# A change to a kernel

A Trainium2 kernel in Tile for eight cores. Each change is traced through the code before it is run; then its result is given, and at the end why.

## The inputs

From the reference program:

~~~python
kernel_name = 'mk_adaln_ffn_d2_seqx_r8_968af3'
~~~

The reference program's inputs, by name, type and shape, before any split over the cores:

~~~text
x: bfloat16 [32, 128, 128]
cond_512: bfloat16 [32, 64]
L0_cond_weight: bfloat16 [128, 128]
L0_cond_bias: bfloat16 [128]
L0_cond_affine_w: bfloat16 [128, 64]
L0_cond_affine_b: bfloat16 [128]
L0_ffn_Wg: bfloat16 [128, 8]
L0_ffn_W1: bfloat16 [8, 128, 176]
L0_ffn_W2: bfloat16 [8, 128, 176]
L0_ffn_W3: bfloat16 [8, 176, 128]
L0_ffn_Ws1: bfloat16 [128, 352]
L0_ffn_Ws2: bfloat16 [128, 352]
L0_ffn_Ws3: bfloat16 [352, 128]
L1_cond_down_project: bfloat16 [128, 32]
L1_cond_down_gamma: bfloat16 [64, 32]
L1_cond_down_beta: bfloat16 [64, 32]
L1_cond_up_project: bfloat16 [32, 128]
L1_cond_up_gamma: bfloat16 [64, 128]
L1_cond_up_beta: bfloat16 [64, 128]
L1_ffn_ln1_g: bfloat16 [128]
L1_ffn_ln1_b: bfloat16 [128]
L1_ffn_w_qkv: bfloat16 [128, 384]
L1_ffn_b_qkv: bfloat16 [384]
L1_ffn_w_o: bfloat16 [128, 128]
L1_ffn_b_o: bfloat16 [128]
L1_ffn_ln2_g: bfloat16 [128]
L1_ffn_ln2_b: bfloat16 [128]
L1_ffn_gate_w: bfloat16 [128, 8]
L1_ffn_gate_b: bfloat16 [8]
L1_ffn_W1: bfloat16 [8, 128, 512]
L1_ffn_b1: bfloat16 [8, 512]
L1_ffn_W2: bfloat16 [8, 512, 128]
L1_ffn_b2: bfloat16 [8, 128]
~~~

## The kernel

This version passes the check below.

~~~python
import functools
import numpy as np
import ml_dtypes
from contextlib import ExitStack
from concourse import bass, mybir
from concourse.libnrt import (TRN2_NUM_CORES_PER_NODE, PhysicalAddress, get_dma_mask_from_physical,
                              logical_to_physical_core_id)
F32 = mybir.dt.float32
BF16 = mybir.dt.bfloat16
ALU = mybir.AluOpType
ACT = mybir.ActivationFunctionType
AX = mybir.AxisListType
ALL = ("core_a", "core_b", "hbm")
def input_shard_spec():
    return {"x": (ALL, None, None), "cond_512": (ALL, None)}
def _const_table():
    p = np.arange(128)
    ident = np.eye(128, dtype=np.float32)
    fold = np.eye(128, dtype=np.float32)
    fold[127, :] = -1.0
    ejc = np.stack([np.where(p % 32 == 8 * j, -1.0, 0.0) for j in range(4)], axis=1)
    mask = np.stack([((p % 32) // 8 == j).astype(np.float32) for j in range(4)], axis=1)
    sel = np.zeros((128, 128), np.float32)
    for e in range(8):
        sel[e, 16 * e:16 * e + 16] = 1.0 / 16.0
    return (ident.astype(ml_dtypes.bfloat16),
            np.concatenate([fold, ejc, mask, sel], axis=1).astype(ml_dtypes.bfloat16))
@functools.cache
def _phys(node_id_4):
    return [logical_to_physical_core_id(lg, node_id_4, trn_type="TRN2") for lg in range(TRN2_NUM_CORES_PER_NODE)]
def send_to_first(tc, cc, sem, every, mine):
    for arm in tc.SwitchCoreId([mybir.EngineType.Pool]):
        rank = arm.logical % 8
        phys = _phys(arm.node_id_4)
        first = (arm.logical - rank) % TRN2_NUM_CORES_PER_NODE
        dst = phys[first]
        pa = PhysicalAddress.from_phys(dst)
        cc.remote_dma(every[:, rank, :], mine, remote_sem=sem, pid=pa.pnc, routing_id=pa.rid,
                      dma_engine_mask=get_dma_mask_from_physical(phys[first + rank], dst))
        if rank == 0:
            total = sum(get_dma_mask_from_physical(phys[first + r], dst).bit_count() for r in range(8))
            cc.wait_inc(sem, total, acquire=[every])
def after(tc, inst, prev):
    tc.add_manual_dep(inst.ins, prev.ins.name,
                      mybir.DependencyInfo(mybir.DependencyClass.NoSync, mybir.DependencyReason.DATA),
                      reason="queue order")
def drain(*gens):
    for g in gens:
        for _ in g:
            pass
def weave(a, b, na=1, nb=1):
    live = [a, b]
    while live:
        for g, n in ((a, na), (b, nb)):
            if g in live:
                for _ in range(n):
                    if next(g, StopIteration) is StopIteration:
                        live.remove(g)
                        break
def kernel(tc, ins, outs):
    nc = tc.nc
    V, S, G, T, Y = nc.vector, nc.scalar, nc.gpsimd, nc.tensor, nc.sync
    out = outs[0]
    itab, ctab = [nc.inline_tensor(a, name=n) for a, n in zip(_const_table(), ("itab", "ctab"))]
    with ExitStack() as es:
        P1 = es.enter_context(tc.tile_pool(name="persist", bufs=1))
        W = es.enter_context(tc.tile_pool(name="work", bufs=2))
        H3 = es.enter_context(tc.tile_pool(name="hid", bufs=5))
        PM = es.enter_context(tc.tile_pool(name="psm", bufs=6, space=bass.MemoryType.PSUM))
        PC = es.enter_context(tc.tile_pool(name="psacc", bufs=1, space=bass.MemoryType.PSUM))
        def pt(name, shape, dt=BF16):
            return P1.tile(shape, dt, name=name)
        def wt(name, shape, dt=BF16):
            return W.tile(shape, dt, name=name, tag=name)
        def psm(shape, dt=F32):
            return PM.tile(list(shape), dt, name="m", tag="m")
        def row(name):
            return ins[name].rearrange("(o c) -> o c", o=1)
        def col(name):
            return ins[name].rearrange("(c o) -> c o", o=1)
        accs = [PC.tile([128, 256], F32, name=f"acc{h}") for h in range(2)]
        identt = pt("identt", [128, 128])
        consts = pt("consts", [128, 264])
        cond = pt("cond", [4, 64])
        aw = pt("aw", [128, 64])
        wc = pt("wc", [128, 128])
        xtok = pt("xtok", [128, 4, 128])
        cA = pt("cA", [128, 2])
        cB = pt("cB", [128, 8])
        wg = pt("wg", [128, 8])
        ws1 = pt("ws1", [128, 384])
        ws2 = pt("ws2", [128, 384])
        ws3 = pt("ws3", [128, 3, 128])
        w1a = pt("w1a", [128, 8, 176])
        w2a = pt("w2a", [128, 8, 176])
        w3 = pt("w3", [128, 11, 128])
        dp = pt("dp", [128, 32])
        up = pt("up", [32, 128])
        everyA = pt("everyA", [128, 8, 256])
        everyB = [pt(f"everyB{s}", [128, 8, 128]) for s in range(2)]
        gb = pt("gb", [128, 320])
        wqkv = pt("wqkv", [128, 384])
        wo = pt("wo", [128, 128])
        bo_row = pt("bo_row", [1, 128])
        condT = pt("condT", [128, 4])
        wu = pt("wu", [128, 4, 128])
        bor = pt("bor", [128, 128])
        ones1 = pt("ones1", [128, 128])
        acts = [pt(f"act{h}", [128, 256]) for h in range(2)]
        gw = pt("gw", [128, 8])
        grow = pt("grow", [128, 8])
        m1 = pt("m1", [128, 8, 512])
        m2 = pt("m2", [128, 32, 128])
        b2 = pt("b2", [8, 128])
        Y.dma_start(out=cond[:], in_=ins["cond_512"][:, :])
        S.dma_start(out=aw[:], in_=ins["L0_cond_affine_w"][:, :])
        Y.dma_start(out=identt[:], in_=itab[:, :])
        S.dma_start(out=wc[:], in_=ins["L0_cond_weight"][:, :])
        G.dma_start(out=cA[:, 0:1], in_=col("L0_cond_affine_b"))
        G.dma_start(out=cA[:, 1:2], in_=col("L0_cond_bias"))
        xv = ins["x"].rearrange("s l c -> l s c")
        for h in range(2):
            Y.dma_start(out=xtok[:, 2 * h:2 * h + 2, :], in_=xv[:, 2 * h:2 * h + 2, :])
        Y.dma_start(out=ws1[:, 0:352], in_=ins["L0_ffn_Ws1"][:, :])
        Y.dma_start(out=ws2[:, 0:352], in_=ins["L0_ffn_Ws2"][:, :])
        for h in range(2):
            for w, n in ((w1a, "L0_ffn_W1"), (w2a, "L0_ffn_W2")):
                Y.dma_start(out=w[:, 4 * h:4 * h + 4, :], in_=ins[n][4 * h:4 * h + 4].rearrange("e c h -> c e h"))
        G.dma_start(out=wg[:], in_=ins["L0_ffn_Wg"][:, :])
        G.dma_start(out=gb[0:64, 0:32], in_=ins["L1_cond_down_gamma"][:, :])
        G.dma_start(out=gb[0:64, 32:64], in_=ins["L1_cond_down_beta"][:, :])
        G.dma_start(out=gb[0:64, 64:192], in_=ins["L1_cond_up_gamma"][:, :])
        for i, n in enumerate(["L1_ffn_ln1_g", "L1_ffn_ln1_b", "L1_ffn_ln2_g", "L1_ffn_ln2_b"]):
            Y.dma_start(out=cB[:, i:i + 1], in_=col(n))
        Y.dma_start(out=ws3[:, 0:2, :], in_=ins["L0_ffn_Ws3"][0:256, :].rearrange("(c p) k -> p c k", p=128))
        Y.dma_start(out=ws3[0:96, 2, :], in_=ins["L0_ffn_Ws3"][256:352, :])
        Y.dma_start(out=w3[:], in_=ins["L0_ffn_W3"].rearrange("e h k -> (e h) k").rearrange("(p c) k -> p c k", c=11))
        Y.dma_start(out=consts[:], in_=ctab[:, :])
        Y.dma_start(out=cB[:, 4:7], in_=ins["L1_ffn_b_qkv"].rearrange("(k c) -> c k", k=3))
        Y.dma_start(out=wqkv[:], in_=ins["L1_ffn_w_qkv"][:, :])
        Y.dma_start(out=wo[:], in_=ins["L1_ffn_w_o"][:, :])
        ident = identt[:]
        fold = consts[:, 0:128]
        ejc = consts[:, 128:132]
        sel8 = consts[0:8, 136:264]
        zeros = pt("zeros", [128, 128])
        V.memset(zeros[:], 0.0)
        warm = pt("warm", [128, 2], F32)
        S.activation(warm[:], zeros[:, 0:2], ACT.Silu)
        nhalf = pt("nhalf", [128, 4], F32)
        V.memset(nhalf[:], -0.5)
        V.memset(condT[64:128, :], 0.0)
        V.memset(ones1[:], 0.0)
        V.memset(ones1[0:1, :], 1.0)
        V.memset(ws1[:, 352:384], 0.0)
        V.memset(ws2[:, 352:384], 0.0)
        V.memset(ws3[96:128, 2, :], 0.0)
        V.memset(gb[64:128, :], 0.0)
        V.memset(grow[:], 0.0)
        V.memset(bor[:], 0.0)
        V.memset(wu[:], 0.0)
        for t in acts:
            V.memset(t[:], 0.0)
        with tc.high_priority(offset=-3000):
            for _ in range(36):
                T.matmul(accs[0][:, 0:128], zeros[:], zeros[:], start=True, stop=True)
        tr_ps = psm([128, 2, 128], BF16)
        T.transpose(tr_ps[0:64, 1, 0:4], cond[:], ident[0:4, 0:4])
        T.transpose(tr_ps[0:64, 0, :], aw[:], ident)
        wc_ps = psm([128, 128], BF16)
        T.transpose(wc_ps[:], wc[:], ident)
        awT = pt("awT", [64, 128])
        wT = pt("wT", [128, 128])
        wT2 = pt("wT2", [128, 128])
        V.tensor_copy(condT[0:64, :], tr_ps[0:64, 1, 0:4])
        V.tensor_copy(awT[:], tr_ps[0:64, 0, :])
        S.activation(wT2[:], wc_ps[:], ACT.Square)
        cAf = pt("cAf", [128, 2], F32)
        V.tensor_copy(cAf[:], cA[:])
        st_ps = psm([128, 8])
        T.matmul(st_ps[:, 0:4], awT[:], condT[0:64, :], start=True, stop=True)
        sT = pt("sT", [128, 4], F32)
        V.tensor_scalar(sT[:], st_ps[:, 0:4], 0.125, cAf[:, 0:1], ALU.mult, ALU.add)
        s2 = pt("s2", [128, 4])
        V.tensor_tensor(s2[:], sT[:], sT[:], ALU.mult)
        V.tensor_copy(wT[:], wc_ps[:])
        d_ps = psm([128, 8])
        T.matmul(d_ps[:, 0:4], wT2[:], s2[:], start=True, stop=True)
        dd = pt("dd", [128, 4], F32)
        V.tensor_scalar(dd[:], d_ps[:, 0:4], 1e-8, None, ALU.add)
        dco = pt("dco", [128, 4], F32)
        for h in range(2):
            dpow = G.tensor_tensor(dco[:, 2 * h:2 * h + 2], dd[:, 2 * h:2 * h + 2], nhalf[:, 0:2], ALU.pow)
        for e in (everyA, *everyB):
            after(tc, G.memset(e[:], 0.0), dpow)
        G.dma_start(out=gb[0:64, 192:320], in_=ins["L1_cond_up_beta"][:, :])
        G.dma_start(out=dp[:], in_=ins["L1_cond_down_project"][:, :])
        G.dma_start(out=up[:], in_=ins["L1_cond_up_project"][:, :])
        Y.dma_start(out=m1[:], in_=ins["L1_ffn_W1"].rearrange("e c h -> c e h"))
        Y.dma_start(out=b2[:], in_=ins["L1_ffn_b2"][:, :])
        Y.dma_start(out=bo_row[:], in_=row("L1_ffn_b_o"))
        Y.dma_start(out=gw[:], in_=ins["L1_ffn_gate_w"][:, :])
        Y.dma_start(out=grow[0:1, :], in_=row("L1_ffn_gate_b"))
        for h in range(2):
            Y.dma_start(out=m2[:, 16 * h:16 * h + 16, :],
                        in_=ins["L1_ffn_W2"][4 * h:4 * h + 4].rearrange("e f k -> (e f) k").rearrange("(c p) k -> p c k", p=128))
        weff = pt("weff", [128, 4, 128])
        for b in range(4):
            V.tensor_scalar(weff[:, b, :], wT[:], sT[:, b:b + 1], None, ALU.mult)
        xT = pt("xT", [128, 512])
        yf = pt("yf", [128, 512], F32)
        yT = pt("yT", [128, 512])
        for h in range(2):
            hs = slice(h * 256, h * 256 + 256)
            x_ps = psm([128, 256], BF16)
            for t in range(2):
                T.transpose(x_ps[:, t * 128:(t + 1) * 128], xtok[:, 2 * h + t, :], ident)
            S.copy(xT[:, hs], x_ps[:])
        for h in range(2):
            hs = slice(h * 256, h * 256 + 256)
            y_ps = psm([128, 256])
            for t in range(2):
                b = 2 * h + t
                sl = slice(b * 128, (b + 1) * 128)
                T.matmul(y_ps[:, t * 128:(t + 1) * 128], weff[:, b, :], xT[:, sl], start=True, stop=True)
            for t in range(2):
                b = 2 * h + t
                sl = slice(b * 128, (b + 1) * 128)
                if t == 0:
                    V.tensor_scalar(yf[:, sl], y_ps[:, 0:128], dco[:, b:b + 1], cAf[:, 1:2], ALU.mult, ALU.add)
                else:
                    yact = S.activation(yf[:, sl], y_ps[:, 128:256], ACT.Identity, bias=cAf[:, 1:2],
                                        scale=dco[:, b:b + 1])
            ylast = V.tensor_scalar(yT[:, hs], yf[:, hs], 256.0, -256.0, ALU.min, ALU.max)
        w1p = pt("w1p", [128, 11, 128])
        w2p = pt("w2p", [128, 11, 128])
        def permute(h):
            for eng, dst, src, prev in ((S.copy, w1p, w1a, yact), (V.tensor_copy, w2p, w2a, ylast)):
                inst = eng(dst[:, :, 64 * h:64 * h + 64],
                           src[:].rearrange("q e h -> q (e h)").rearrange("q (p c) -> q c p", c=11)[:, :, 64 * h:64 * h + 64])
                if h == 1 or dst is w2p:
                    after(tc, inst, prev)
        wd = pt("wd", [128, 4, 32])
        zb = pt("zb", [128, 128])
        m1p = pt("m1p", [128, 8, 512])
        cBf = pt("cBf", [128, 8], F32)
        maskf = pt("maskf", [128, 4], F32)
        foldg = pt("foldg", [128, 128])
        g1c, b1c, g2c, b2c, bqc, bkc, bvc = [cBf[:, i:i + 1] for i in range(7)]
        def cond1():
            after(tc, G.tensor_copy(cBf[:, 0:7], cB[:, 0:7]), dpow)
            after(tc, G.tensor_copy(maskf[:], consts[:, 132:136]), dpow)
            dn_ps = psm([128, 4, 64])
            for b in range(4):
                T.matmul(dn_ps[:, b, :], condT[:, b:b + 1].broadcast_to([128, 128]), gb[:, 0:64], start=True, stop=True)
            dn = pt("dn", [128, 4, 64], F32)
            S.copy(dn[:], dn_ps[:])
            wdt = pt("wdt", [128, 4, 32], F32)
            G.tensor_tensor(wdt[:], dn[:, :, 0:32], dp[:].unsqueeze(1).broadcast_to([128, 4, 32]), ALU.mult)
            G.tensor_tensor(wd[:], wdt[:], dn[:, :, 32:64], ALU.add)
            yield
            us = pt("us", [32, 4, 256], F32)
            wut = pt("wut", [32, 4, 128], F32)
            for q in range(2):
                up_ps = psm([32, 2, 256])
                for i in range(2):
                    b = 2 * q + i
                    T.matmul(up_ps[:, i, :], condT[:, b:b + 1].broadcast_to([128, 32]), gb[:, 64:320], start=True, stop=True)
                bs = slice(2 * q, 2 * q + 2)
                S.copy(us[:, bs, :], up_ps[:])
                G.tensor_tensor(wut[:, bs, :], us[:, bs, 0:128], up[:].unsqueeze(1).broadcast_to([32, 2, 128]), ALU.mult)
                G.tensor_tensor(wu[0:32, bs, :], wut[:, bs, :], us[:, bs, 128:256], ALU.add)
                yield
        def fold1():
            after(tc, G.tensor_scalar(foldg[:], fold, g2c, None, ALU.mult), dpow)
            G.tensor_copy(foldg[:, 127:128], cB[:, 3:4])
            for e2 in range(4):
                f_ps = [psm([128, 512]) for _ in range(2)]
                for i in range(2):
                    T.matmul(f_ps[i][:], foldg[:], m1[:, 2 * e2 + i, :], start=True, stop=True)
                for i in range(2):
                    S.copy(m1p[:, 2 * e2 + i, :], f_ps[i][:])
                yield
            G.dma_start(out=m1p[127:128, :, :].rearrange("o e f -> o (e f)"),
                        in_=ins["L1_ffn_b1"].rearrange("e f -> (e f)").rearrange("(o f) -> o f", o=1), accum_op=ALU.add)
            z_ps = psm([128, 128])
            T.matmul(z_ps[:], sel8, b2[:], start=True, stop=True)
            S.copy(zb[:], z_ps[:])
            yield
        vaugs, mexps, nts = [], [], []
        for h in range(2):
            va = pt(f"vaug{h}", [128, 2, 16, 9])
            G.memset(va[:, :, :, 8:9], 1.0)
            me = pt(f"mexp{h}", [128, 2, 128])
            G.memset(me[:], 0.0)
            n2 = pt(f"n2{h}", [128, 2, 128])
            n2p = pt(f"n2p{h}", [128, 2, 128])
            G.memset(n2p[:], 1.0)
            vaugs.append(va)
            mexps.append(me)
            nts.append((n2, n2p))
        def gates(src, wmat, brow, box):
            lg_ps = psm([128, 2, 8])
            for t in range(2):
                T.matmul(lg_ps[:, t, :], src[:, t * 128:(t + 1) * 128], wmat, start=True, stop=brow is None)
                if brow is not None:
                    T.matmul(lg_ps[:, t, :], ones1[:], brow, start=False, stop=True)
            lg = lg_ps
            mx = wt("mx", [128, 2, 8], F32)
            for t in range(2):
                V.max(mx[:, t, :], lg[:, t, :])
            df = wt("df", [128, 2], F32)
            V.tensor_tensor(df[:], mx[:, :, 0], mx[:, :, 1], ALU.subtract)
            th = wt("th", [128, 2], F32)
            S.activation(th[:], df[:], ACT.Tanh, scale=0.5)
            yield
            ga = wt("ga", [128, 2, 8], F32)
            gc = wt("gc", [128, 2, 8], F32)
            V.tensor_tensor(ga[:], lg[:], mx[:, :, 1:2].broadcast_to([128, 2, 8]), ALU.is_ge)
            V.tensor_tensor(gc[:], lg[:], mx[:, :, 0:1].broadcast_to([128, 2, 8]), ALU.is_ge)
            wl = wt("wl", [128, 2], F32)
            V.tensor_scalar(wl[:], th[:], -0.5, 0.5, ALU.mult, ALU.add)
            V.tensor_tensor(gc[:], gc[:], th[:].unsqueeze(2).broadcast_to([128, 2, 8]), ALU.mult)
            V.tensor_tensor(ga[:], ga[:], wl[:].unsqueeze(2).broadcast_to([128, 2, 8]), ALU.mult)
            ge = wt("ge", [128, 2, 128])
            gev = ge[:].rearrange("p t (e r) -> p t e r", r=16)
            g8 = None
            if brow is None:
                V.tensor_tensor(gev, ga[:].unsqueeze(3).broadcast_to([128, 2, 8, 16]),
                                gc[:].unsqueeze(3).broadcast_to([128, 2, 8, 16]), ALU.add)
            else:
                g8 = wt("g8", [128, 2, 8])
                V.tensor_tensor(g8[:], ga[:], gc[:], ALU.add)
                G.tensor_copy(gev, g8[:].unsqueeze(3).broadcast_to([128, 2, 8, 16]))
            g_ps = psm([128, 256], BF16)
            for t in range(2):
                T.transpose(g_ps[:, t * 128:(t + 1) * 128], ge[:, t, :], ident)
            gt = wt("G", [128, 256])
            S.copy(gt[:], g_ps[:])
            box.append((gt, g8))
            yield
        last_silu = [None]
        PAIRS = [(11, 12), (13, 0), (1, 2), (3, 4), (5, 6), (7, 8), (9, 10)]
        def ffn0(h, gbox, box):
            ts = slice(h * 256, (h + 1) * 256)
            y = yT[:, ts]
            acc = accs[h][:]
            def wts(c):
                if c < 11:
                    return w1p[:, c, :], w2p[:, c, :], w3[:, c, :]
                q = c - 11
                return ws1[:, 128 * q:128 * q + 128], ws2[:, 128 * q:128 * q + 128], ws3[:, q, :]
            def down(pair, hd):
                for i, c in enumerate(pair):
                    if c == 11:
                        T.matmul(acc, ident, xT[:, ts], start=True, stop=False, skip_group_check=True)
                    T.matmul(acc, wts(c)[2], hd[:, i, :], start=False, stop=(c == 10), skip_group_check=True)
            late = []
            def finish(pair, hd):
                i0 = 0 if pair[0] < 11 else 1
                if pair[1] < 11:
                    V.tensor_tensor(hd[:, i0:2, :], hd[:, i0:2, :],
                                    gbox[0][0][:].unsqueeze(1).broadcast_to([128, 2 - i0, 256]), ALU.mult)
                down(pair, hd)
            for k, pair in enumerate(PAIRS):
                pa = psm([128, 2, 256])
                pb = psm([128, 2, 256])
                for i, c in enumerate(pair):
                    T.matmul(pa[:, i, :], wts(c)[0], y, start=True, stop=True)
                for i, c in enumerate(pair):
                    T.matmul(pb[:, i, :], wts(c)[1], y, start=True, stop=True)
                sa = H3.tile([128, 2, 256], BF16, name="sa", tag="sa")
                hd = H3.tile([128, 2, 256], BF16, name="hd", tag="hd")
                last_silu[0] = S.activation(sa[:], pa[:], ACT.Silu)
                V.tensor_tensor(hd[:], sa[:], pb[:], ALU.mult)
                late.append((pair, hd))
                if len(late) > 2:
                    finish(*late.pop(0))
                yield
            for one in late:
                finish(*one)
            x1 = wt("x1", [128, 256])
            S.copy(x1[:], acc)
            box.append(x1)
            yield
        def stats(src, nm):
            st = wt(nm + "st", [128, 2, 6], F32)
            mv = wt(nm + "mv", [128, 2, 2], F32)
            for t in range(2):
                V.bn_stats(st[:, t, :], src[:, t, :])
            for t in range(2):
                V.bn_aggr(mv[:, t, :], st[:, t, :])
            ve = wt(nm + "ve", [128, 2], F32)
            V.tensor_scalar(ve[:], mv[:, :, 1], 1e-5, None, ALU.add)
            rs = wt(nm + "rs", [128, 2], F32)
            G.tensor_tensor(rs[:], ve[:], nhalf[:, 0:2], ALU.pow)
            return mv, rs
        SC = float(1.0 / np.sqrt(8.0))
        class Attn:
            def __init__(self, h, x1):
                self.h, self.x1 = h, x1
                self.va, self.me = vaugs[h], mexps[h]
                self.x3 = accs[h][:].rearrange("p (t c) -> p t c", t=2)
                self.PT, self.mt = {}, {}
            def pre(self):
                h, x1, va = self.h, self.x1, self.va
                dn = psm([32, 256])
                for t in range(2):
                    T.matmul(dn[:, t * 128:(t + 1) * 128], wd[:, 2 * h + t, :], x1[:, t * 128:(t + 1) * 128], start=True, stop=True)
                yield
                act = self.act = acts[h]
                S.activation(act[0:32, :], dn[:], ACT.Relu)
                x2p = psm([128, 2, 128])
                for t in range(2):
                    T.matmul(x2p[:, t, :], x1[:, t * 128:(t + 1) * 128], ident, start=(t == 0), stop=False, skip_group_check=True)
                for t in range(2):
                    T.matmul(x2p[:, t, :], act[:, t * 128:(t + 1) * 128], wu[:, 2 * h + t, :], start=False, stop=True,
                             skip_group_check=True)
                yield
                mv, rs = stats(x2p, "l1")
                yield
                x2 = x2p
                n = wt("n1", [128, 2, 128])
                for t in range(2):
                    V.tensor_scalar(n[:, t, :], x2[:, t, :], mv[:, t, 0:1], rs[:, t:t + 1], ALU.subtract, ALU.mult)
                n_ps = psm([128, 256], BF16)
                for t in range(2):
                    T.transpose(n_ps[:, t * 128:(t + 1) * 128], n[:, t, :], ident)
                hT = wt("hT", [128, 256])
                S.activation(hT[:], n_ps[:], ACT.Identity, bias=b1c, scale=g1c)
                yield
                qp = psm([128, 256])
                T.matmul(qp[:], wqkv[:, 0:128], hT[:], start=True, stop=True)
                kp = psm([128, 256])
                T.matmul(kp[:], wqkv[:, 128:256], hT[:], start=True, stop=True)
                vp = psm([128, 2, 128])
                for t in range(2):
                    T.matmul(vp[:, t, :], hT[:, t * 128:(t + 1) * 128], wqkv[:, 256:384], start=True, stop=True)
                qb = wt("qb", [128, 2, 128])
                S.activation(qb[:].rearrange("p s q -> p (s q)"), qp[:], ACT.Identity, bias=bqc)
                kb = self.kb = wt("kb", [128, 2, 128])
                S.activation(kb[:].rearrange("p s q -> p (s q)"), kp[:], ACT.Identity, bias=bkc)
                S.copy(va[:, :, :, 0:8], vp[:].rearrange("p s (h d) -> p s h d", d=8))
                qm = self.qm = wt("qm", [128, 2, 4, 128])
                for j in range(4):
                    V.tensor_scalar(qm[:, :, j, :], qb[:], maskf[:, j:j + 1], None, ALU.mult)
                yield
            def score(self, s):
                sb = [psm([128, 4, 128]) for _ in range(4)]
                for j in range(4):
                    for g in range(4):
                        r = slice(32 * g, 32 * g + 32)
                        T.matmul(sb[g][:, j, :], self.qm[r, s, j, :], self.kb[r, s, :], start=True, stop=True)
                for g in range(4):
                    V.reduce_max(self.me[:, s, :].rearrange("p (h d) -> p h d", d=8)[:, 4 * g:4 * g + 4, 0], sb[g][:],
                                 axis=AX.X)
            def maxT(self, s):
                mt_ps = psm([128, 128], BF16)
                T.transpose(mt_ps[:], self.me[:, s, :], ident)
                self.mt[s] = wt("mt", [128, 128])
                S.copy(self.mt[s][:], mt_ps[:])
                self.PT[s] = wt("PT", [128, 4, 4, 128])
            def expT(self, s):
                kb, qm, mt = self.kb, self.qm, self.mt[s]
                rr = [slice(32 * g, 32 * g + 32) for g in range(4)]
                sp = [psm([128, 4, 128]) for _ in range(4)]
                for g in range(4):
                    T.matmul(sp[g][:].rearrange("p j q -> p (j q)"), kb[rr[g], s, :],
                             qm[rr[g], s, :, :].rearrange("p j q -> p (j q)"), start=True, stop=False,
                             skip_group_check=True)
                for j in range(4):
                    for g in range(4):
                        T.matmul(sp[g][:, j, :], ejc[rr[g], j:j + 1].broadcast_to([32, 128]), mt[rr[g], :],
                                 start=False, stop=(j == 3), skip_group_check=True)
                for g in range(4):
                    e = S.activation(self.PT[s][:, g, :, :], sp[g][:], ACT.Exp, scale=SC)
                    if self.h == 0 and s == 0:
                        after(tc, e, last_silu[0])
            def value(self, s):
                PT, va = self.PT[s], self.va
                op = psm([128, 16, 9])
                for hh in range(16):
                    T.matmul(op[:, hh, :], PT[:, hh // 4, hh % 4, :], va[:, s, hh, :], start=True, stop=True)
                rc = wt("rc", [128, 16], F32)
                V.reciprocal(rc[:], op[:, :, 8])
                ob = wt("ob", [128, 16, 8])
                V.tensor_tensor(ob[:], op[:, :, 0:8], rc[:].unsqueeze(2).broadcast_to([128, 16, 8]), ALU.mult)
                yield
                ot_ps = psm([128, 128], BF16)
                T.transpose(ot_ps[:], ob[:].rearrange("p h d -> p (h d)"), ident)
                oT = wt("oT", [128, 128])
                S.copy(oT[:], ot_ps[:])
                T.matmul(self.x3[:, s, :], oT[:], wo[:], start=False, stop=(s == 1), skip_group_check=True)
                yield
            def bias(self):
                bo_ps = psm([1, 128])
                T.matmul(bo_ps[:], cB[:, 6:7], wo[:], start=True, stop=True)
                V.tensor_tensor(bor[0:1, :], bo_ps[:], bo_row[:], ALU.add)
            def resid(self):
                h, x1, x3 = self.h, self.x1, self.x3
                for t in range(2):
                    sl = slice(t * 128, (t + 1) * 128)
                    T.matmul(x3[:, t, :], x1[:, sl], ident, start=(t == 0), stop=False, skip_group_check=True)
                    T.matmul(x3[:, t, :], self.act[:, sl], wu[:, 2 * h + t, :], start=False, stop=False, skip_group_check=True)
                    T.matmul(x3[:, t, :], ones1[:], bor[:], start=False, stop=False, skip_group_check=True)
            def post(self):
                x3 = self.x3
                mv, rs = stats(x3, "l2")
                yield
                n2, n2p = nts[self.h]
                for t in range(2):
                    V.tensor_scalar(n2[:, t, :], x3[:, t, :], mv[:, t, 0:1], rs[:, t:t + 1], ALU.subtract, ALU.mult)
                G.tensor_copy(n2p[:, :, 0:127], n2[:, :, 0:127])
                n_ps = psm([128, 256], BF16)
                for t in range(2):
                    T.transpose(n_ps[:, t * 128:(t + 1) * 128], n2[:, t, :], ident)
                h2T = wt("h2T", [128, 256])
                S.activation(h2T[:], n_ps[:], ACT.Identity, bias=b2c, scale=g2c)
                p_ps = psm([128, 256], BF16)
                for t in range(2):
                    T.transpose(p_ps[:, t * 128:(t + 1) * 128], n2p[:, t, :], ident)
                self.nT = wt("nT", [128, 256])
                S.copy(self.nT[:], p_ps[:])
                yield
                gbox = []
                yield from gates(h2T, gw[:], grow[:], gbox)
                self.g1, g8 = gbox[0]
                self.xe = wt("xe", [128, 8, 256])
                for e2 in range(4):
                    gps = psm([128, 2, 256])
                    for i in range(2):
                        for t in range(2):
                            T.matmul(gps[:, i, t * 128:(t + 1) * 128],
                                     g8[:, t, 2 * e2 + i:2 * e2 + i + 1].broadcast_to([128, 128]), ident,
                                     start=True, stop=True)
                    V.tensor_tensor(self.xe[:, 2 * e2:2 * e2 + 2, :], self.nT[:].unsqueeze(1).broadcast_to([128, 2, 256]),
                                    gps[:], ALU.mult)
                    if e2 % 2:
                        yield
        def moe(h, at, mines):
            x1, g1, acc = at.x1, at.g1, at.x3
            for t in range(2):
                T.matmul(acc[:, t, :], x1[:, t * 128:(t + 1) * 128], ident, start=False, stop=False, skip_group_check=True)
            late = []
            def down(c0, hd):
                for t in range(2):
                    for i in range(2):
                        T.matmul(acc[:, t, :], hd[:, i, t * 128:(t + 1) * 128], m2[:, c0 + i, :], start=False,
                                 stop=(c0 + i == 31), skip_group_check=True)
            for e in range(8):
                xe = at.xe[:, e, :]
                for q in range(2):
                    k = 2 * e + q
                    u = psm([128, 2, 256])
                    for i in range(2):
                        c = 2 * q + i
                        T.matmul(u[:, i, :], m1p[:, e, 128 * c:128 * c + 128], xe, start=True, stop=True)
                    hd = H3.tile([128, 2, 256], BF16, name="mh", tag="mh")
                    if k % 8 in (2, 5, 7):
                        V.tensor_scalar(hd[:], u[:], 0.0, None, ALU.max)
                    else:
                        S.activation(hd[:], u[:], ACT.Relu)
                    if len(late) >= 2:
                        down(*late.pop(0))
                    late.append((4 * e + 2 * q, hd))
                yield
            for t in range(2):
                T.matmul(acc[:, t, :], g1[:, t * 128:(t + 1) * 128], zb[:], start=False, stop=False, skip_group_check=True)
            for one in late:
                down(*one)
            for t in range(2):
                if t == 0:
                    S.copy(mines[:, t, :], acc[:, t, :])
                else:
                    V.tensor_copy(mines[:, t, :], acc[:, t, :])
            yield
        mineA = pt("mineA", [128, 2, 128])
        mineB = pt("mineB", [128, 2, 128])
        ov = out.rearrange("(r q s) l c -> q s l r c", r=8, q=2)
        with tc.collective(replica_groups=[list(range(8))], shared_outs=[e[:] for e in (everyA, *everyB)], sems=3) as cc:
            g0a, g0b, x1a, x1b = [], [], [], []
            fa, fb = ffn0(0, g0a, x1a), ffn0(1, g0b, x1b)
            permute(0)
            next(fa)
            permute(1)
            ga, gb_ = gates(yT[:, 0:256], wg[:], None, g0a), gates(yT[:, 256:512], wg[:], None, g0b)
            next(ga)
            next(fa)
            drain(ga)
            next(fa)
            c1 = cond1()
            next(fa)
            next(c1)
            next(fa)
            drain(c1)
            next(fa)
            next(gb_)
            drain(fa)
            A = Attn(0, x1a[0])
            ap = A.pre()
            next(fb)
            drain(gb_)
            next(ap)
            next(fb)
            next(ap)
            next(fb)
            next(ap)
            f1 = fold1()
            next(fb)
            next(f1)
            next(ap)
            next(fb)
            next(f1)
            drain(ap)
            drain(fb)
            A.bias()
            B = Attn(1, x1b[0])
            bp = B.pre()
            A.score(0)
            next(bp)
            next(f1)
            A.maxT(0)
            next(bp)
            A.score(1)
            A.expT(0)
            next(bp)
            A.resid()
            next(bp)
            A.maxT(1)
            v = A.value(0)
            next(v)
            drain(bp)
            A.expT(1)
            drain(v)
            B.score(0)
            v = A.value(1)
            next(v)
            drain(v)
            ap = A.post()
            next(ap)
            B.maxT(0)
            B.score(1)
            next(ap)
            B.expT(0)
            next(ap)
            drain(f1)
            B.resid()
            B.maxT(1)
            next(ap)
            v = B.value(0)
            next(v)
            B.expT(1)
            drain(v)
            drain(ap)
            ma = moe(0, A, mineA)
            v = B.value(1)
            next(ma)
            next(v)
            next(ma)
            drain(v)
            weave(B.post(), ma)
            send_to_first(tc, cc, cc.sems[0], everyA[:], mineA[:].rearrange("p s c -> p (s c)"))
            ev = everyA[:].rearrange("p r (s c) -> p r s c", s=2)
            for s in range(2):
                Y.dma_start(out=ov[0, s], in_=ev[:, :, s, :])
            drain(moe(1, B, mineB))
            for s in range(2):
                send_to_first(tc, cc, cc.sems[1 + s], everyB[s][:], mineB[:, s, :])
            for s in range(2):
                (Y if s == 0 else S).dma_start(out=ov[1, s], in_=everyB[s][:])
~~~

## The check

Each version is built for the chip and then run in the instruction-level simulator with its race detector on. The run must end, and the outputs must be finite and agree with the reference within bounds. A version can fail by a data race, a semaphore race, a deadlock, NaN or inf, wrong values, a read of memory that it has not written, or a refusal by the build. The simulator fills memory that was never written with NaN and refuses most reads of bytes that still belong to an earlier tile. Tile gives a tile its slot at its first write; tiles of one tag take their slots in the order in which the code first writes them, while other ready work may be reordered; a deadlock over slots is found when the kernel is built. The race detector takes semaphore waits and drains, with what follows from them, as order. Queue order serves between TensorE's matmuls and transposes, except in the row-tile case below; on another engine it does not order a compute instruction's write after an earlier compute instruction's read, whatever the distance. It also counts as data races, when nothing orders them, two engines on one PSUM bank and 32-partition quadrant, reads included; two matmuls from different row tiles of one tiling mode into one bank and quadrant; and two Pool instructions in which different Q7 cores both read or both write the same 16 partitions, the cores being counted from each operand's start partition. A wait on an engine's compute instruction covers its earlier compute instructions. Most reads of SBUF or PSUM bytes last written under another tensor's name are refused, padding included.

## Change 1, to the kernel above

~~~diff
--- before.py
+++ after.py
@@ -44,6 +44,9 @@
     tc.add_manual_dep(inst.ins, prev.ins.name,
                       mybir.DependencyInfo(mybir.DependencyClass.NoSync, mybir.DependencyReason.DATA),
                       reason="queue order")
+def ahead(tc, g, n=150):
+    with tc.high_priority(offset=n):
+        next(g, None)
 def drain(*gens):
     for g in gens:
         for _ in g:
@@ -159,7 +162,7 @@
         V.memset(grow[:], 0.0)
         V.memset(bor[:], 0.0)
         V.memset(wu[:], 0.0)
-        for t in acts:
+        for t in (*acts, everyA, *everyB):
             V.memset(t[:], 0.0)
         with tc.high_priority(offset=-3000):
             for _ in range(36):
@@ -191,8 +194,6 @@
         dco = pt("dco", [128, 4], F32)
         for h in range(2):
             dpow = G.tensor_tensor(dco[:, 2 * h:2 * h + 2], dd[:, 2 * h:2 * h + 2], nhalf[:, 0:2], ALU.pow)
-        for e in (everyA, *everyB):
-            after(tc, G.memset(e[:], 0.0), dpow)
         G.dma_start(out=gb[0:64, 192:320], in_=ins["L1_cond_up_beta"][:, :])
         G.dma_start(out=dp[:], in_=ins["L1_cond_down_project"][:, :])
         G.dma_start(out=up[:], in_=ins["L1_cond_up_project"][:, :])
@@ -359,7 +360,8 @@
             def finish(pair, hd):
                 i0 = 0 if pair[0] < 11 else 1
                 if pair[1] < 11:
-                    V.tensor_tensor(hd[:, i0:2, :], hd[:, i0:2, :],
+                    eng = G if pair in ((1, 2), (5, 6)) else V
+                    eng.tensor_tensor(hd[:, i0:2, :], hd[:, i0:2, :],
                                     gbox[0][0][:].unsqueeze(1).broadcast_to([128, 2 - i0, 256]), ALU.mult)
                 down(pair, hd)
             for k, pair in enumerate(PAIRS):
@@ -574,6 +576,8 @@
                 else:
                     V.tensor_copy(mines[:, t, :], acc[:, t, :])
             yield
+        def hot(g):
+            ahead(tc, g)
         mineA = pt("mineA", [128, 2, 128])
         mineB = pt("mineB", [128, 2, 128])
         ov = out.rearrange("(r q s) l c -> q s l r c", r=8, q=2)
@@ -586,8 +590,8 @@
             ga, gb_ = gates(yT[:, 0:256], wg[:], None, g0a), gates(yT[:, 256:512], wg[:], None, g0b)
             next(ga)
             next(fa)
-            drain(ga)
             next(fa)
+            hot(ga)
             c1 = cond1()
             next(fa)
             next(c1)
@@ -595,23 +599,25 @@
             drain(c1)
             next(fa)
             next(gb_)
+            next(fa)
             drain(fa)
             A = Attn(0, x1a[0])
             ap = A.pre()
+            hot(ap)
             next(fb)
             drain(gb_)
-            next(ap)
+            hot(ap)
             next(fb)
-            next(ap)
             next(fb)
-            next(ap)
+            hot(ap)
             f1 = fold1()
             next(fb)
             next(f1)
-            next(ap)
+            hot(ap)
             next(fb)
             next(f1)
-            drain(ap)
+            next(fb)
+            hot(ap)
             drain(fb)
             A.bias()
             B = Attn(1, x1b[0])
@@ -637,21 +643,22 @@
             next(v)
             drain(v)
             ap = A.post()
-            next(ap)
+            hot(ap)
             B.maxT(0)
             B.score(1)
-            next(ap)
+            hot(ap)
             B.expT(0)
-            next(ap)
+            hot(ap)
             drain(f1)
             B.resid()
             B.maxT(1)
-            next(ap)
+            hot(ap)
             v = B.value(0)
             next(v)
             B.expT(1)
             drain(v)
-            drain(ap)
+            hot(ap)
+            hot(ap)
             ma = moe(0, A, mineA)
             v = B.value(1)
             next(ma)
~~~

### Trace

1. Diff, hunk by hunk.
 - `ahead`: new helper, one `next` under `tc.high_priority(offset=150)`.
 - The zeroing of `everyA`, `everyB0`, `everyB1` moves from Pool (after `dpow`) to VectorE, beside `acts`.
 - `finish`: the in-place gate multiply of `hd` goes to Pool for pairs (1,2) and (5,6).
 - `hot(g)`: wrapper over `ahead`.
 - Layer 0 order: `ga`'s second step comes after the third `next(fa)`; one explicit `next(fa)` precedes `drain(fa)`.
 - `A.pre` is stepped by `hot`, shifted against `fb`.
 - `A.post` is stepped by `hot`; the closing `drain(ap)` becomes two `hot(ap)`.
 - No shape, pool size or semaphore count changes.

2. `ahead`: does the context stay open across a yield? The `with` lives in `ahead`, not in the generator, so it closes when `next` returns. `next(g, None)` swallows exhaustion, so a surplus step would pass silently, and a missing one leaves part of the generator untraced. The counts below therefore matter.

3. Memsets: who writes `everyA` before its reads? `V.memset(t[:], 0.0)` writes all of [128, 8, 256] under the tile's own name, and `[128, 8, 128]` for each `everyB`. This precedes `tc.collective(... shared_outs=...)`, the remote writes, and the output DMAs that read on every core. The operand is bf16 in SBUF, legal on VectorE, like the `acts` memsets in the same loop.

4. Removed Pool memsets: what ordering left with them? Each carried only `after(..., dpow)`, a NoSync queue edge that no data needs. `dpow` is still assigned and still used by `cond1` and `fold1`. Can a peer's remote write now overtake the VectorE memset on the first core? The write targets a declared shared out, and the memset stands in that tile's access history before the collective opens. Tile derives its waits from that history, whatever the engine. The ready signal's own code is not printed, and no printed line ties it to Pool's queue.

5. Pool multiply: are the operands legal? `hd` comes from `H3` (SBUF, bf16) and `gbox[0][0]` is `gt` from `W` (SBUF, bf16). GpSimd cannot touch PSUM, as the Trainium skill states under PSUM; neither operand is there. Both pairs give `i0 = 0`, so the shape is [128, 2, 256], with `gt` broadcast in the middle dim as `dp` already is on Pool in `cond1`. The names `G` and `eng` are not shadowed: `wt("G", ...)` is only a tag string.

6. Order around that multiply. VectorE writes `hd` with `sa * pb`; Pool reads and rewrites it; TensorE reads it in `down`. Each is a cross-engine dependency on one tile, so each gets a wait. A later `hd` in that slot is first written by VectorE after the release, which depends on all accessors, TensorE included. Could two Pool instructions clash across Q7 cores? The Trainium skill's GPSIMD page says consecutive Pool instructions are no barrier between cores, with core k serving its own 16 partitions. `hd` and `gt` start at partition 0 and span 128, so core k stays on 16k to 16k+15. The neighbours (`wdt`, `wut`, `foldg`) also start at 0.

7. Gate availability, h = 0. `fa` calls: k=0, then `next(ga)`, k=1, k=2, then `hot(ga)`. At k=2 `late` holds three, and `finish` pops (11,12), whose `pair[1]` is 12, so no gate is read. `hot(ga)` runs from the first yield to `box.append`. At k=3 the popped pair is (13,0) and reads `gbox[0]`, filled by then. One `hot(ga)` suffices because nothing follows the generator's last yield.

8. Rest of `fa`: k=3, `next(c1)`, k=4, `drain(c1)`, k=5, `next(gb_)`, k=6, then `drain(fa)` flushes (7,8) and (9,10), copies `x1` and fills `x1a`. `Attn(0, x1a[0])` follows. The chain still ends at c=10.

9. `A.pre` has five yields: after `dn`, `x2p`, stats, `hT` and `qm`. `hot(ap)` occurs before fb k=0, after `drain(gb_)`, after k=2, after k=3 with `next(f1)`, and after k=5. That is five, so `qb`, `kb`, `va` and `qm` are written before `A.score(0)`. `wd` and `wu` come from `c1`, already drained. For `fb`, the gate is first read at k=3, after `drain(gb_)`. `drain(fb)` does k=6 and the tail before `Attn(1, x1b[0])`.

10. `A.post` has six yields: stats, `nT`, two inside `gates`, and e2 = 1 and 3. The `hot(ap)` calls are one after `drain(v)`, one after `B.score(1)`, one after `B.expT(0)`, one after `B.maxT(1)`, and two more after the next `drain(v)`: six. The fifth sets `self.g1` and `xe[:, 0:4]`, the sixth `xe[:, 4:8]`. Nothing is left unwritten when `moe(0, A, mineA)` reads `at.xe` and `at.g1`.

11. Can priority plus the new interleaving deadlock tag `m` (6 slots)? First writes keep code order, so the code order need only be feasible.
 - `ga`'s `lg_ps` spans k=1 and k=2: itself plus `pa`, `pb` is 3.
 - `gb_`'s `lg_ps` spans fa k=6, `dn` and fb k=0. `dn` stays until its Relu, so the peak is `lg`, `dn`, `pa`, `pb` = 4; then `g_ps` fits.
 - `x2p` spans fb k=1 to k=3 and one `fold1` step: 3.
 - In post, `lg` lives over `drain(f1)`, where two `f_ps` make 3, and over one `mt_ps`.
 `score` and `expT` take 4 each, at points the diff leaves unchanged. `hd` peaks at 3 of 5. `G` holds at most 2 of 2: `g0a`'s last reader is in `fa`'s drain, and post's third `gt` comes after both `ffn0` runs.

12. Can hoisting break an accumulation? `x2p` uses `start=(t == 0)`, so t=1 relies on t=0's clear. All four matmuls are in one `hot` step with one offset, so their relative priority is unchanged. The t=1 product reads the same ready `x1` and cannot become ready earlier. In `gates`, the two products of `h2T` are traced together with the bias products of `ones1` and `grow`, and Tile keeps TensorE's matmuls into one bank of one tile in traced queue order. The long group in `accs[0]` holds no hot matmul: stats in post read `x3` only after the `value` writes.

13. `after(tc, e, last_silu[0])`: at `A.expT(0)` all seven `fb` Silus exist, so the edge points backward in code. No hot step contains that activation, and with the edge pointing backward in code no cycle arises.

14. Weighing. No fault was found; every generator is stepped to its last yield. The riskiest new access is the VectorE zeroing of the shared outs against remote writes, covered by its place before `tc.collective(... shared_outs=...)`. Next is the Pool multiply, closed by its SBUF operands and the tile dependencies on `hd`. The version is expected to pass.

Verdict before the run: it passes the check (chance of passing: 84 in 100).

### Result

The version passed the check.

## Why change 1 passed

A near version failed with a data race:

~~~text
concourse.bass_interp.WorkerRaceCondition: Worker process crashed during simulation: 1 (exit code 1)
Worker 1 raised bass_rust.RaceCondition: Multi-core race on everyA_128: prior op issued by core 0, current op issued by core 4 (detected on core 0)
WRITE(everyA_128) without proper synchronization with prior op WRITE(everyA_128) which is core 0 Pool instruction #35, but this WRITE is only synchronized with core 0 Pool instructions through #4.
Prior Instruction I-435 :  PL Memset wait:S[DMAHOSTGEN0_88]>=16 out=[dt.bfloat16@everyA_128_set:[[2048, 128], [1, 2048]]] mode=Const constant=0  update:S[Pool_88]++1 layer=timed_kernel
[cut]
~~~

From that version to this one:

~~~diff
--- before.py
+++ after.py
@@ -163,5 +163,5 @@
         V.memset(bor[:], 0.0)
         V.memset(wu[:], 0.0)
-        for t in acts:
+        for t in (*acts, everyA, *everyB):
             V.memset(t[:], 0.0)
         with tc.high_priority(offset=-3000):
@@ -271,8 +271,6 @@
                 S.copy(us[:, bs, :], up_ps[:])
                 G.tensor_tensor(wut[:, bs, :], us[:, bs, 0:128], up[:].unsqueeze(1).broadcast_to([32, 2, 128]), ALU.mult)
-                wu_last = G.tensor_tensor(wu[0:32, bs, :], wut[:, bs, :], us[:, bs, 128:256], ALU.add)
-                yield
-            for e in (everyA, *everyB):
-                after(tc, G.memset(e[:], 0.0), wu_last)
+                G.tensor_tensor(wu[0:32, bs, :], wut[:, bs, :], us[:, bs, 128:256], ALU.add)
+                yield
         def fold1():
             after(tc, G.tensor_scalar(foldg[:], fold, g2c, None, ALU.mult), dpow)
~~~

The riskiest place is the zeroing of `everyA` and `everyB` on core 0. Peers write into these tiles remotely, and no wait on core 0 stands in front of a peer's write. A peer knows only what core 0's ready signal carries. `for t in (*acts, everyA, *everyB):` with `V.memset(t[:], 0.0)` is traced before `with tc.collective(...) as cc:`, so the signal can cover the memsets.

The near version traced them on Pool in `cond1()`, behind `wu_last`. That generator runs only inside the `with`, at `next(c1)` and `drain(c1)`, after the collective has opened. The message names the pair: core 0's Pool Memset I-435, instruction #35, and core 4's write, which was ordered only after Pool instructions through #4. Nothing made core 4 hold back for #35.

The rule is that, where the peers wait for nothing from this core but its ready signal, as here, a local write to a shared output which the peers' writes must follow has to be traced before the collective opens. It comes from the message together with the code; the ready signal's own lines are not printed, so its exact place is likely. The engine is not what decides: the starting kernel's Pool memsets, behind `dpow`, also stood before the `with` and passed.

The Pool multiply in `finish` is safe by its SBUF operands and Tile's dependencies on `hd`.

On a chip. No chip run of this version is shown, and a pass in the simulator leaves that open.

The trace in hindsight. The forecast was right. Steps 3 and 4 decided it: the VectorE memsets stand in the tiles' history before the collective opens. Recounted: five yields and five `hot(ap)` calls in `pre`, six and six in `post`; a first gate read at k=3; peaks of 3, 4 and 3 slots of 6 in tag `m` over the spans of `ga`'s `lg_ps`, `gb_`'s `lg_ps` and `x2p`. Step 4 rested on the ready signal, whose code is not printed; the near run supports it, since writes traced after the opening were not covered. The pass also settles for the build and the simulator the doubts of steps 6, 11 and 12 about the Pool multiply, the slots and the hoisted matmuls.

To carry over. When the zeroing of a collective's shared outputs moves, check that it is traced before `tc.collective` opens, following generators to where they are stepped rather than where they are defined; a peer's write was not ordered after a memset traced later.
